# Re-slotting the score-bank rotation of an attention kernel: the max transposes and sum transposes move between the two halves of a step, with their copies, normalisations and expert banks

A Trainium2 kernel in raw Bass, reviewed for correctness before it was run.

## The reference

~~~python
import numpy as np
import jax
import jax.numpy as jnp
def _softmax(x, axis=-1):
    return jax.nn.softmax(x, axis=axis)
def _gelu(x):
    return jax.nn.gelu(x, approximate=True)
def _silu(x):
    return jax.nn.silu(x)
def _sigmoid(x):
    return jax.nn.sigmoid(x)
def _layernorm(x, axis=-1, eps=1e-05):
    m = jnp.mean(x, axis=axis, keepdims=True)
    v = jnp.var(x, axis=axis, keepdims=True)
    return (x - m) / jnp.sqrt(v + eps)
def _scatter_add(tgt, idx, src, axis=0):
    return tgt.at[idx].add(src)
def _segment_sum(src, seg, n):
    return jax.ops.segment_sum(src, seg, n)
kernel_name = 'mk_adaln_d1_jaxref_r8_dbde34'
def setup_inputs(seed: int=0):
    np.random.seed(seed)
    _w = jnp.asarray
    def _L0_attn_setup():
        import jax, jax.numpy as jnp
        import numpy as np
        D_MODEL = 128
        NUM_HEADS = 16
        D_K = D_MODEL // NUM_HEADS
        ROPE_THETA = 10000.0
        def _apply_rope(t):
            S, dk = (t.shape[-2], t.shape[-1])
            inv_freq = 1.0 / ROPE_THETA ** (jnp.arange(0, dk, 2) / dk)
            angles = jnp.outer(jnp.arange(S), inv_freq)
            cos = jnp.repeat(jnp.cos(angles), 2, axis=-1).astype(t.dtype)
            sin = jnp.repeat(jnp.sin(angles), 2, axis=-1).astype(t.dtype)
            t_even = t[..., 0::2]
            t_odd = t[..., 1::2]
            t_rot = jnp.stack([-t_odd, t_even], axis=-1).reshape(t.shape)
            return t * cos + t_rot * sin
        key = jax.random.key(seed)
        kx, kq, kk, kv, ko = jax.random.split(key, 5)
        B, S = (4, 256)
        std = (2.0 / (D_MODEL + D_MODEL)) ** 0.5
        def w(k):
            return jax.random.truncated_normal(k, -3.0, 3.0, (D_MODEL, D_MODEL), jnp.float32) * std
        return {'x': jax.random.normal(kx, (B, S, D_MODEL), jnp.float32), 'Wq': w(kq), 'Wk': w(kk), 'Wv': w(kv), 'Wo': w(ko)}
    _L0_attn_in = _L0_attn_setup()
    def _L0_ffn_setup():
        import jax, jax.numpy as jnp
        import numpy as np
        B, S, D, T = (4, 512, 128, 8)
        key = jax.random.key(seed)
        k1, k2, k3, k4 = jax.random.split(key, 4)
        x = jax.random.normal(k1, (B, S, D), dtype=jnp.float32)
        tile_sigs = jax.random.normal(k2, (T, D), dtype=jnp.float32)
        bound = 1.0 / np.sqrt(D)
        W = jax.random.uniform(k3, (T, D, D), minval=-bound, maxval=bound, dtype=jnp.float32)
        b = jax.random.uniform(k4, (T, D), minval=-bound, maxval=bound, dtype=jnp.float32)
        return {'x': x, 'tile_sigs': tile_sigs, 'W': W, 'b': b}
    _L0_ffn_in = _L0_ffn_setup()
    _L0_c = _w((lambda *s: np.random.randn(*s).astype(np.float32) * 0.05)(2, 128))
    _L0_wmod = _w((lambda *s: np.random.randn(*s).astype(np.float32) * 0.05)(128, 6 * 128) * 128 ** (-0.5))
    _d = {'L0_attn_x': _L0_attn_in['x'], 'L0_attn_Wq': _L0_attn_in['Wq'], 'L0_attn_Wk': _L0_attn_in['Wk'], 'L0_attn_Wv': _L0_attn_in['Wv'], 'L0_attn_Wo': _L0_attn_in['Wo'], 'L0_ffn_tile_sigs': _L0_ffn_in['tile_sigs'], 'L0_ffn_W': _L0_ffn_in['W'], 'L0_ffn_b': _L0_ffn_in['b'], 'L0_c': _L0_c, 'L0_wmod': _L0_wmod}
    _x0 = _d['L0_attn_x']
    _d['L0_attn_x'] = jax.random.normal(jax.random.fold_in(jax.random.key(seed), 1), (2, 1024, 128), dtype=_x0.dtype)
    del _x0
    return _d
def reference(L0_attn_x, L0_attn_Wq, L0_attn_Wk, L0_attn_Wv, L0_attn_Wo, L0_ffn_tile_sigs, L0_ffn_W, L0_ffn_b, L0_c, L0_wmod):
    def _L0_attn_ref(x, Wq, Wk, Wv, Wo):
        import jax, jax.numpy as jnp
        import numpy as np
        D_MODEL = 128
        NUM_HEADS = 16
        D_K = D_MODEL // NUM_HEADS
        ROPE_THETA = 10000.0
        def _apply_rope(t):
            S, dk = (t.shape[-2], t.shape[-1])
            inv_freq = 1.0 / ROPE_THETA ** (jnp.arange(0, dk, 2) / dk)
            angles = jnp.outer(jnp.arange(S), inv_freq)
            cos = jnp.repeat(jnp.cos(angles), 2, axis=-1).astype(t.dtype)
            sin = jnp.repeat(jnp.sin(angles), 2, axis=-1).astype(t.dtype)
            t_even = t[..., 0::2]
            t_odd = t[..., 1::2]
            t_rot = jnp.stack([-t_odd, t_even], axis=-1).reshape(t.shape)
            return t * cos + t_rot * sin
        B, S, D = x.shape
        H, dk = (NUM_HEADS, D_K)
        q = jnp.einsum('bsi,io->bso', x, Wq).reshape(B, S, H, dk).swapaxes(1, 2)
        k = jnp.einsum('bsi,io->bso', x, Wk).reshape(B, S, H, dk).swapaxes(1, 2)
        v = jnp.einsum('bsi,io->bso', x, Wv).reshape(B, S, H, dk).swapaxes(1, 2)
        q = _apply_rope(q)
        k = _apply_rope(k)
        scores = jnp.einsum('bhqd,bhkd->bhqk', q, k) / dk ** 0.5
        causal = jnp.tril(jnp.ones((S, S), dtype=bool))
        scores = jnp.where(causal, scores, -jnp.inf)
        attn = jax.nn.softmax(scores, axis=-1)
        out = jnp.einsum('bhqk,bhkd->bhqd', attn, v)
        out = out.swapaxes(1, 2).reshape(B, S, D)
        return jnp.einsum('bsi,io->bso', out, Wo)
    def _L0_ffn_ref(x, tile_sigs, W, b):
        import jax, jax.numpy as jnp
        import numpy as np
        B, S, D, T = (4, 512, 128, 8)
        scores = jnp.einsum('bsd,td->bst', x, jnp.sign(tile_sigs))
        idx = jnp.argmax(scores, axis=-1)
        all_out = jnp.einsum('bsd,tde->bste', x, W) + b[None, None]
        out = jnp.take_along_axis(all_out, idx[:, :, None, None], axis=2)
        return out[:, :, 0, :]
    x = L0_attn_x
    mod = (_silu(L0_c) @ L0_wmod).reshape(L0_c.shape[0], 6, 1, -1)
    sa, ca, ga, sb, cb, gb = (mod[:, 0], mod[:, 1], mod[:, 2], mod[:, 3], mod[:, 4], mod[:, 5])
    ga = (2 * (ga >= 0) - 1) * jnp.maximum(jnp.abs(ga), 0.25)
    gb = (2 * (gb >= 0) - 1) * jnp.maximum(jnp.abs(gb), 0.25)
    h = _layernorm(x, axis=-1) * (1 + ca) + sa
    x = x + ga * _L0_attn_ref(h, L0_attn_Wq, L0_attn_Wk, L0_attn_Wv, L0_attn_Wo)
    h = _layernorm(x, axis=-1) * (1 + cb) + sb
    x = x + gb * _L0_ffn_ref(h, L0_ffn_tile_sigs, L0_ffn_W, L0_ffn_b)
    return x
_drawn_inputs = setup_inputs
def setup_inputs(seed=0):
    import zlib
    import numpy as np
    out = dict(_drawn_inputs(seed))
    spreads = {}
    factors = {'L0_ffn_b': 4.694}
    for name, (base, spread) in spreads.items():
        noise = np.random.default_rng([zlib.crc32(name.encode()), seed]).standard_normal(out[name].shape)
        drawn = base * np.exp(spread * noise) if base else spread * noise
        out[name] = jnp.asarray(drawn.astype(out[name].dtype))
    for name, factor in factors.items():
        out[name] = (out[name] * factor).astype(out[name].dtype)
    return out
~~~

## The kernel before

This version passed the check below.

Parts that the change does not touch are left out, as marked.

~~~python
from contextlib import ExitStack
import numpy as np
import concourse.bass as bass
from concourse import mybir
F32 = mybir.dt.float32
BF16 = mybir.dt.bfloat16
ALU = mybir.AluOpType
ACT = mybir.ActivationFunctionType
AX_X = mybir.AxisListType.X
P = 128
BATCH, SEQ, D = 2, 1024, 128
HEADS = 16
DK = D // HEADS
EXPERTS = 8
TILES = SEQ // P
CHUNK = 512
CT = CHUNK // P
GH = 4
GROUPS = BATCH * HEADS // GH
GPB = HEADS // GH
SCALE = float(DK) ** -0.5
EPS = 1e-5
COMBOS = 6
TAKEN_BY = ((slice(0, 3), slice(3, 6, 2), slice(4, 5)), (slice(2, 5), slice(0, 6, 5), slice(1, 2)))
SROWS = COMBOS * DK
ZROWS = 96
MROW = ZROWS
VW = 32
NEG = -1.0e30
def max_items():
    hi = [("diag", h, (i,)) for i in (4, 6) for h in (0, 1)]
    hi += [("wide", h, (6, 4)) for h in (0, 1)] + [("wide", h, (7, 5)) for h in (0, 1)]
    hi += [("two", h, (5, 4, 7, 4)) for h in (0, 1)]
    hi += [("full", h, (i, pr)) for i in range(4, 8) for pr in (0, 1) for h in (0, 1)]
    lo = [("diag", h, (i,)) for i in (0, 2) for h in (0, 1)]
    lo += [("wide", h, (2, 0)) for h in (0, 1)] + [("wide", h, (3, 1)) for h in (0, 1)]
    lo += [("two", h, (1, 0, 3, 0)) for h in (0, 1)]
    return hi, lo
HI, LO = max_items()
ITEMS = HI + LO
NI, NHI = len(ITEMS), len(HI)
STEPS = [(1, j) for j in range(8)] + [(0, j) for j in range(4)]
NS = len(STEPS)
PRING = 3
RING = 3
SLOTS = []
for _k in range(NS):
    SLOTS += [(_k, 0), (_k, 1)] + {1: ["max_low"], 3: ["sums_low"], 9: ["max_high"], 11: ["sums_high"]}.get(_k, [])
assert len(SLOTS) % 2 == 0 and NI % RING == 0
SHARE = [(1, 1, 1, 1), (0, 1, 1, 1), (0, 1, 2, 1), (0, 1, 2, 1), (0, 1, 2, 1), (0, 1, 1, 1), (0, 1, 1, 0), (0, 1, 1, 0),
         (0, 1, 1, 1), (0, 1, 1, 1), (0, 1, 1, 0), (0, 1, 1, 0)]
assert sum(map(sum, SHARE)) == NI and NS % PRING == 0
NORM_AT = sum(map(sum, SHARE[:4]))
LAG = 2
def held_by(engine, always, count, *waits):
    counts = [(s, n if isinstance(n, int) else engine.to_reg(n)) for s, n in waits]
    engine.wait_ge(always, count)
    for s, n in counts:
        engine.wait_ge(s, n)
def rope_tables():
    inv = (1.0 / np.float32(10000.0) ** (np.arange(0, DK, 2, dtype=np.float32) / np.float32(DK))).astype(np.float32)
    ang = np.outer(np.arange(SEQ, dtype=np.float32), inv).astype(np.float32)
    cos = np.repeat(np.cos(ang), 2, axis=-1)
    sin = np.repeat(np.sin(ang), 2, axis=-1)
    sin[:, 0::2] *= -1.0
    both = np.stack([cos, sin]).astype(np.float32).reshape(2, TILES, P, DK)
    return np.ascontiguousarray(both.transpose(2, 0, 1, 3))
def adaln_block_kernel(nc, x, wq, wk, wv, wo, sigs, w_ffn, b_ffn, cond, wmod, rope, out):
    x_t = x.rearrange("b (t p) d -> p (b t) d", p=P)
    out_t = out.rearrange("b (t p) d -> p (b t) d", p=P)
    parts_dram = nc.dram_tensor("parts_dram", (2, GROUPS * GH, DK, COMBOS, SEQ), BF16).ap()
    with ExitStack() as ctx:
        def sb(name, shape, dt=F32):
            return ctx.enter_context(nc.sbuf_tensor(name, shape, dt))
        def psum(name, shape):
            return ctx.enter_context(nc.psum_tensor(name, shape, F32))
        def sem(name):
            return ctx.enter_context(nc.semaphore(name))
        st = psum("st", [P, 4, CHUNK])
        ring = psum("ring", [P, RING, CHUNK])
        pv = psum("pv", [P, CHUNK])
        ident = sb("ident", [P, P])
        ident_bf = sb("ident_bf", [P, P], BF16)
# ... lines 84 to 161 left out
        xh_ready, xt_full, ht_ready = sem("xh_ready"), sem("xt_full"), sem("ht_ready")
        qk_full, v_full, v_read, rot_ready, roped_ready = sem("qk_full"), sem("v_full"), sem("v_read"), sem("rot_ready"), sem("roped_ready")
        qkt_full, part1, res1, part2, part3 = sem("qkt_full"), sem("part1"), sem("res1"), sem("part2"), sem("part3")
        parts_out = [sem(f"parts_out{c}") for c in range(4)]
        kq_in = [[sem(f"kq_in{p}{h}") for h in range(2)] for p in range(2)]
        m_in = [[sem(f"m_in{p}{h}") for h in range(2)] for p in range(2)]
        s_full, s_free = sem("s_full"), sem("s_free")
        rmax_ready, msplit, mparts_ready = sem("rmax_ready"), sem("msplit"), sem("mparts_ready")
        mtp_full, mt_ready = sem("mtp_full"), sem("mt_ready")
        st_full, p_ready, masked, pv_done, vg_ready = sem("st_full"), sem("p_ready"), sem("masked"), sem("pv_done"), sem("vg_ready")
        u_ready, ut_full, rden_done, att_ready = sem("u_ready"), sem("ut_full"), sem("rden_done"), sem("att_ready")
        at_full, at_ready, wo_full, x2_ready = sem("at_full"), sem("at_ready"), sem("wo_full"), sem("x2_ready")
        stats2, aggr2, var2, rstd2, xh2_ready = sem("stats2"), sem("aggr2"), sem("var2"), sem("rstd2"), sem("xh2_ready")
        xt2_full, h2t_ready, sc_full, route, oh_ready = sem("xt2_full"), sem("h2t_ready"), sem("sc_full"), sem("route"), sem("oh_ready")
        oht_full, oht_ready, bias_full = sem("oht_full"), sem("oht_ready"), sem("bias_full")
        x2b_ready, y_full, acc_step, scaled_done = sem("x2b_ready"), sem("y_full"), sem("acc_step"), sem("scaled_done")
        pool_sum, fin_pool, out_done = sem("pool_sum"), sem("fin_pool"), sem("out_done")
        gates_ready = sem("gates_ready")
        y_banks = [st[:, 0, :], st[:, 1, :], st[:, 3, :], ring[:, 2, :], pv[:], st[:, 2, :]]
        def first_bank(what):
            return 2 * (SLOTS.index(what) % 2)
        def max_bank(hl):
            b = first_bank("max_high" if hl else "max_low")
            return st[0:GH * 3 * CT, b, 0:64].bitcast(BF16)
        def sums_bank(c):
            return st[:, first_bank("sums_high" if c else "sums_low"), :]
        def y_tile(n):
            return 2 * (n % 2) + (n // 2) % 2, n // 4
        def qk_bank(c, ten):
            return ring[:, ten, :] if c < 3 else st[:, ten, :]
        block = ctx.enter_context(nc.Block())
        @block.sync
        def _(sp):
            def load_x(c):
                sp.dma_start(x_sb[:, CT * c:CT * c + CT, :], x_t[:, CT * c:CT * c + CT, :]).then_inc(x_in[c], 16)
            load_x(0)
            sp.dma_start(small[32:32 + EXPERTS, :], sigs).then_inc(small_in, 16)
            for n, w in enumerate((wq, wk, wv)):
                sp.dma_start(wqkv[:, D * n:D * n + D], w).then_inc(wqkv_in, 16)
            load_x(1)
            sp.dma_start(rope_sb[:], rope).then_inc(rope_in, 16)
            load_x(2)
            load_x(3)
            sp.dma_start(wo_sb[:], wo).then_inc(late_in, 16)
            sp.dma_start(wffn[:], w_ffn.rearrange("t d e -> d t e")).then_inc(late_in, 16)
# ... lines 207 to 223 left out
            def load_maxima(a, par, hl):
                sp.wait_ge(mt_ready, 2 * (2 * a + par) + (1 if hl else 2))
                sp.dma_start(qs[par][MROW:MROW + 3, hl, :, :], mt[par][hl][:]).then_inc(m_in[par][hl], 16)
            for c in range(2):
# ... lines 228 to 237 left out
            for c in range(2, 4):
                sp.wait_ge(parts_out[c], 16 * 6)
            def group(a, par, loads, more):
                u = 2 * a + par
                load_maxima(a, par, 0)
                if loads:
                    held_by(sp, x_in[0], 16, (st_full, 2 * NS * u + 16))
                    load_stacks(a + 1, par, 1)
                if more:
                    load_maxima(a + par, 1 - par, 1)
                if loads:
                    held_by(sp, x_in[0], 16, (st_full, 2 * NS * (u + 1)))
                    load_stacks(a + 1, par, 0)
            group(0, 0, True, True)
# ... lines 252 to 257 left out
            for e in range(4):
                sp.wait_ge(acc_step, 16 * (e + 1) if e < 3 else 80)
                if e < 3:
                    sp.wait_ge(fin_pool, e + 1)
# ... lines 262 to 264 left out
        def _(pe):
            pe.wait_ge(const_done, 1)
            pe.wait_ge(small_in, 32)
            pe.transpose(ring[:, 0, 0:BATCH], small[0:BATCH, :], ident[0:BATCH, 0:BATCH])
            pe.transpose(st[:, 0, 0:EXPERTS], small[32:32 + EXPERTS, :], ident[32:32 + EXPERTS, 32:32 + EXPERTS]).then_inc(small_full, 1)
            def modulation():
                pe.wait_ge(dve_c, 8)
# ... lines 272 to 286 left out
            def projections(c):
# ... lines 288 to 290 left out
                for t in range(CT):
                    if c >= 2:
                        pe.wait_ge(rot_ready, 2 * (c - 2) + t // 2 + 1)
                    last = pe.matmul(st[:, 2 * (c % 2) + t // 2, 2 * D * (t % 2):2 * D * (t % 2 + 1)], ht[:, P * t:P * t + P],
                                     wqkv[:, 0:2 * D], start=True, stop=True)
                    if t % 2:
                        last.then_inc(qk_full, 1)
                pe.wait_ge(v_read, c)
                for t in range(CT):
                    last = pe.matmul(pv[:, P * t:P * t + P], ht[:, P * t:P * t + P], wqkv[:, 2 * D:3 * D], start=True, stop=True)
                last.then_inc(v_full, 1)
            def qk_transposes(c):
# ... lines 303 to 321 left out
            def max_item(a, par, n):
# ... lines 323 to 328 left out
                pe.wait_ge(s_free, NI * (2 * a + par) + n + 1)
                bank = ring[:, n % RING, :]
                def mm(col, pair, i, j, w, start=True, stop=True):
                    return pe.matmul(bank[:, col:col + P * w], q[0:ZROWS, i // CT, 2 * pair + half, P * (i % CT):P * (i % CT) + P],
                                     k[0:ZROWS, j // CT, 2 * pair + half, P * (j % CT):P * (j % CT + w)], start=start, stop=stop)
                if kind == "diag":
                    pe.matmul(bank, ident_bf[:], causal_bf[:].rearrange("p m k -> p (m k)"), start=True, stop=False)
                for pair in range(2):
                    if kind == "diag":
                        for m in range(2):
                            last = mm(P * (2 * m + pair), pair, what[0] + m, what[0] + m, 1, start=False, stop=(pair == 1 and m == 1))
                    elif kind == "wide":
                        last = mm(2 * P * pair, pair, what[0], what[1], 2)
                    elif kind == "two":
                        for m in range(2):
                            last = mm(P * (2 * m + pair), pair, what[2 * m], what[2 * m + 1], 1)
                    elif what[1] == pair:
                        last = mm(0, pair, what[0], 0, 4)
                last.then_inc(s_full, 1)
            def slot_free(u, what, first, more):
                p = SLOTS.index(what) - 2
                while p >= 0 and SLOTS[p] == ("sums_low" if first else None if more else "max_high"):
                    p -= 2
                if p < 0:
                    if first:
                        return mt_ready, 1
                    return (att_ready, 2 * u - 1) if p == -1 else (p_ready, 2 * NS * u + 2)
                if SLOTS[p] == "max_low":
                    return mt_ready, 2 * u + 2
                if SLOTS[p] == "sums_low":
                    return att_ready, 2 * u
                if SLOTS[p] == "max_high":
                    return mt_ready, 2 * u + 3
                k, pair = SLOTS[p]
                return p_ready, 2 * NS * u + 2 * k + pair + 3
            def max_transpose(a, par, hl, *slot_wait):
                held_by(pe, const_done, 1, (mparts_ready, 2 * (2 * a + par) + (1 if hl else 2)), *slot_wait)
                pe.transpose(max_bank(hl), msp[hl][:].rearrange("p k s i -> p (k s i)"), ident_bf[:]).then_inc(mtp_full, 1)
            def score_unit(a, par, k, pair, first, more):
                c, j = STEPS[k]
                u = 2 * a + par
                if k == 0 and pair == 0:
                    pe.wait_ge(m_in[par][1], 16 * (a + 1))
                if k == 8 and pair == 0:
                    pe.wait_ge(m_in[par][0], 16 * (a + 1))
                pe.wait_ge(*slot_free(u, (k, pair), first, more))
                off = max(0, P * j - CHUNK * c)
                for half in range(2):
                    slot = 2 * pair + half
                    last = pe.matmul(st[:, first_bank((k, pair)) + half, off:CHUNK], ks[par][:, j // CT, slot, P * (j % CT):P * (j % CT) + P],
                                     qs[par][:, c, slot, off:CHUNK], start=True, stop=True)
                last.then_inc(st_full, 1)
            def weighted_sum(a, par, k):
# ... lines 382 to 388 left out
                if P * j >= CHUNK * c:
                    pe.wait_ge(masked, 8 * u + (k - 4) + 1)
                pe.wait_ge(p_ready, 2 * NS * u + 2 * k + 2 + 2)
                for s in range(GH):
                    last = pe.matmul(pv[VW * s:VW * s + VW, off:CHUNK], vg[par][:, j, s, :], prob[k % PRING][:, s, off:CHUNK],
                                     start=(j == 0), stop=(j == (7 if c else 3)))
                last.then_inc(pv_done, 1)
            def sum_transposes(u, c):
                pe.wait_ge(u_ready, 2 * u + (2 - c))
                for t in range(CT):
                    last = pe.transpose(sums_bank(c)[:, P * t:P * t + P], uo[c][:, P * t:P * t + P], ident[:])
                last.then_inc(ut_full, 1)
            def out_transposes(e):
                if e == 0:
                    pe.wait_ge(s_free, RING + NI * GROUPS)
                pe.wait_ge(att_ready, 8 if e < 2 else 16)
                pe.wait_ge(h2t_ready, e)
                for t in range(CT):
                    last = pe.transpose(ring[:, 0, P * t:P * t + P], att[:, CT * (e % 2) + t, GPB * (e // 2):GPB * (e // 2) + GPB, :].rearrange("p g e -> p (g e)"), ident[:])
                last.then_inc(at_full, 1)
            def out_projection(e):
# ... lines 410 to 412 left out
                for t in range(CT):
                    last = pe.matmul(ring[:, 1, P * t:P * t + P], att_t[:, P * t:P * t + P], wo_g[:, e // 2, :], start=True, stop=True)
                last.then_inc(wo_full, 1)
            def norm_transposes(e):
# ... lines 417 to 419 left out
                for t in range(CT):
                    last = pe.transpose(ring[:, 0, P * t:P * t + P], xh[:, t, :], ident[:])
                last.then_inc(xt2_full, 1)
            def routing_scores(e):
                pe.wait_ge(h2t_ready, e + 1)
                pe.wait_ge(x2b_ready, e)
                for t in range(CT):
                    last = pe.matmul(ring[:, 1, EXPERTS * t:EXPERTS * (t + 1)], h2t[e][:, P * t:P * t + P], sign_t[:], start=True, stop=True)
                last.then_inc(sc_full, 1)
            def choice_transpose(e):
                pe.wait_ge(oh_ready, e + 1)
                if e < 3:
                    pe.wait_ge(at_ready, e + 2)
                pe.transpose(ring[:, 0, 0:P], onehot[e][:].rearrange("p t e -> p (t e)"), ident[:]).then_inc(oht_full, 1)
            def chosen_bias(e):
                pe.wait_ge(oht_ready, e + 1)
                if e < 3:
                    pe.wait_ge(x2_ready, e + 2)
                pe.matmul(ring[:, 1, :], onehot_t[:], bias_g[:, e // 2, :, :].rearrange("p t e -> p (t e)"), start=True, stop=True).then_inc(bias_full, 1)
            def experts(e, *which):
                for n in which:
                    t, half = y_tile(n)
                    m = 8 * e + n
                    if m >= len(y_banks):
                        before = m - len(y_banks)
                        if before >= 24:
                            pe.wait_ge(acc_step, 48 + 8 * ((before - 24) // 2 + 1))
                        elif n % 2:
                            pe.wait_ge(scaled_done, 4 * (before // 2 + 1))
                        else:
                            pe.wait_ge(acc_step, 16 * (before // 8) + 8 * ((before % 8) // 4 + 1))
                    pe.matmul(y_banks[m % len(y_banks)], h2t[e][:, P * t:P * t + P],
                              wffn_g[:, e // 2, 4 * half:4 * half + 4, :].rearrange("p t e -> p (t e)"), start=True, stop=True).then_inc(y_full, 1)
            def group(a, par, first, more):
                u = 2 * a + par
                na, npar = a + par, 1 - par
                n = 0
                def items(count):
                    nonlocal n
                    for _ in range(count if more else 0):
                        max_item(na, npar, n)
                        n += 1
                for k in range(NS):
                    items(SHARE[k][0])
                    score_unit(a, par, k, 0, first, more)
                    items(SHARE[k][1])
                    if k >= LAG:
                        weighted_sum(a, par, k - LAG)
                    elif not first:
                        weighted_sum(a + par - 1, 1 - par, NS + k - LAG)
                    items(SHARE[k][2])
                    score_unit(a, par, k, 1, first, more)
                    items(SHARE[k][3])
                    if k == 1:
                        max_transpose(a, par, 0, slot_free(u, "max_low", first, more))
                    if k == 3 and not first:
                        pe.wait_ge(*slot_free(u, "sums_low", first, more))
                        sum_transposes(u - 1, 0)
                    if k == 9 and more:
                        max_transpose(na, npar, 1, slot_free(u, "max_high", first, more))
                    if k == 11:
                        pe.wait_ge(*slot_free(u, "sums_high", first, more))
                        sum_transposes(u, 1)
                    if not more:
                        if k == 1:
                            out_transposes(0)
                        if k == 3:
                            out_projection(0)
                        if k == 6:
                            norm_transposes(0)
                        if k == 7:
                            out_transposes(1)
                        if k == 8:
                            routing_scores(0)
                        if k == 9:
                            out_projection(1)
                        if k == 10:
                            choice_transpose(0)
                        if k == 11:
                            chosen_bias(0)
            pe.sem_inc(pv_done, PRING)
# ... lines 501 to 503 left out
            for n in range(NI):
                if n == 2:
                    qk_transposes(3)
                if n == NHI + 6:
                    pe.wait_ge(res1, 8)
                    pe.wait_ge(rot_ready, 8)
                    pe.wait_ge(v_read, 4)
                    max_transpose(0, 0, 1)
                max_item(0, 0, n)
            group(0, 0, True, True)
# ... lines 514 to 516 left out
            group(3, 1, False, False)
            for k in range(NS - LAG, NS):
                weighted_sum(3, 1, k)
            experts(0, 0, 1)
            pe.wait_ge(att_ready, 15)
            sum_transposes(7, 0)
            for e in range(1, 5):
                experts(e - 1, *((0, 1, 2) if e > 1 else (2,)))
                if e < 4:
                    norm_transposes(e)
                experts(e - 1, 3)
                if e == 1:
                    pe.wait_ge(u_ready, 16)
                    pe.wait_ge(att_ready, 16)
                if e < 3:
                    out_transposes(e + 1)
# ... lines 533 to 544 left out
        def _(act):
# ... lines 546 to 552 left out
            def normed(c):
                b = c // 2
                act.wait_ge(xt_full, c + 1)
                if c:
                    act.wait_ge(v_full, c)
                nc.scalar.activation(ht[:], ring[:, 2, :], ACT.Identity, bias=mod_t[:, 0, b:b + 1], scale=mod_t[:, 1, b:b + 1]).then_inc(ht_ready, 1)
            def copy_v(c):
                b = c // 2
                act.wait_ge(v_full, c + 1)
                nc.scalar.copy(v_tok[:, GPB * b:GPB * b + GPB, CT * (c % 2):CT * (c % 2) + CT, :].rearrange("p g t e -> p t g e"),
                               pv[:].rearrange("p (t g e) -> p t g e", t=CT, g=GPB)).then_inc(v_read, 1)
            def first_parts(c):
                for ten in range(2):
# ... lines 566 to 576 left out
            for c in range(4):
# ... lines 578 to 581 left out
                if c < 2:
                    copy_v(c + 2)
            def copy_max(a, par, hl):
                u = 2 * a + par
                act.wait_ge(mtp_full, 2 * u + (1 if hl else 2))
                act.wait_ge(m_in[par][hl], 16 * a)
                nc.scalar.copy(mt[par][hl][:], max_bank(hl)).then_inc(mt_ready, 1)
            def probabilities(a, par, k, pair):
# ... lines 590 to 593 left out
                if pair == 0:
                    act.wait_ge(pv_done, NS * u + k + 1)
                act.wait_ge(st_full, 2 * NS * u + unit + 1)
                b0 = first_bank((k, pair))
                nc.scalar.activation(prob[k % PRING][:, 2 * pair:2 * pair + 2, off:CHUNK], st[:, b0:b0 + 2, off:CHUNK],
                                     ACT.Exp, scale=SCALE).then_inc(p_ready, 1)
            def copy_sums(u, c, first):
                act.wait_ge(pv_done, PRING + NS * u + (8 if c else 12))
                if not first:
                    act.wait_ge(ut_full, 2 * u - (1 if c else 0))
                nc.scalar.copy(uo[c][:], pv[:]).then_inc(u_ready, 1)
            def copy_heads(e):
                act.wait_ge(at_full, e + 1)
                act.wait_ge(wo_full, e)
                nc.scalar.copy(att_t[:], ring[:, 0, :]).then_inc(at_ready, 1)
            def modulated(e):
                act.wait_ge(xt2_full, e + 1)
                nc.scalar.activation(h2t[e][:], ring[:, 0, :], ACT.Identity, bias=mod_t[:, 2, e // 2:e // 2 + 1], scale=mod_t[:, 3, e // 2:e // 2 + 1]).then_inc(h2t_ready, 1)
            def copy_choice(e):
                act.wait_ge(oht_full, e + 1)
                act.wait_ge(bias_full, e)
                nc.scalar.copy(onehot_t[:], ring[:, 0, 0:P]).then_inc(oht_ready, 1)
            def scaled_outputs(e, n):
                t, half = y_tile(n)
                act.wait_ge(y_full, 8 * e + n + 1)
                act.wait_ge(oh_ready, e + 1)
                if e >= 2:
                    act.wait_ge(fin_pool, e - 1)
                for q in range(4):
                    k = 4 * half + q
                    slot = (8 * (t - 2) + k) * P
                    nc.scalar.activation(prob[e % 2][:, slot // CHUNK, slot % CHUNK:slot % CHUNK + P],
                                         y_banks[(8 * e + n) % len(y_banks)][:, P * q:P * q + P], ACT.Identity,
                                         scale=onehot[e][:, t, k:k + 1]).then_inc(scaled_done, 1)
            def group(a, par, first, more):
                u = 2 * a + par
                for k in range(NS):
                    probabilities(a, par, k, 0)
                    if not more:
                        if k == 3:
                            copy_heads(0)
                        if k == 7:
                            modulated(0)
                        if k == 8:
                            copy_heads(1)
                        if k == 11:
                            copy_choice(0)
                    if k == 1 and not first:
                        copy_sums(u - 1, 0, False)
                    if k == 2:
                        copy_max(a, par, 0)
                    if k == 9:
                        copy_sums(u, 1, first)
                    if k == 10 and more:
                        copy_max(a + par, 1 - par, 1)
                    probabilities(a, par, k, 1)
            act.sem_inc(p_ready, 2)
            copy_max(0, 0, 1)
            group(0, 0, True, True)
            with act.Fori(0, 3) as it:
                group(it, 1, False, True)
                group(it + 1, 0, False, True)
            group(3, 1, False, False)
            copy_sums(7, 0, False)
            act.wait_ge(pv_done, PRING + NS * GROUPS)
            for e in range(1, 4):
                scaled_outputs(e - 1, 1)
                modulated(e)
                scaled_outputs(e - 1, 3)
                if e < 3:
                    copy_heads(e + 1)
                scaled_outputs(e - 1, 5)
                copy_choice(e)
                scaled_outputs(e - 1, 7)
        @block.vector
        def _(dve):
# ... lines 670 to 679 left out
            dve.wait_ge(small_full, 1)
            nc.vector.tensor_copy(cond_t[:], ring[:, 0, 0:BATCH]).then_inc(dve_c, 1)
            nc.vector.tensor_scalar(sig_neg[:], st[:, 0, 0:EXPERTS], 0.0, None, ALU.is_lt).then_inc(dve_c, 1)
            dve.wait_ge(dve_c, 2)
            nc.vector.scalar_tensor_tensor(out=sign_t[:], in0=st[:, 0, 0:EXPERTS], scalar=0.0, in1=sig_neg[:],
                                           op0=ALU.is_gt, op1=ALU.subtract).then_inc(dve_c, 1)
            dve.wait_ge(exp_c, 2)
# ... lines 687 to 738 left out
            dve.wait_ge(gate_full, 1)
            nc.vector.tensor_copy(gate_raw[:].rearrange("p g d -> p (g d)"), ring[:, 1, :]).then_inc(gate_raw_ready, 1)
            front_norm(1)
            dve.wait_ge(rope_in, 16)
# ... lines 743 to 749 left out
            def max_item(a, par, n):
# ... lines 751 to 765 left out
                elif kind == "two":
                    i0, i1 = what[0] - t0, what[2] - t0
                    last = nc.vector.tensor_reduce(pmax[:, hl, half:GH:2, i0:i1 + 1:i1 - i0, 2].rearrange("p s i -> p i s"),
                                                   bank.rearrange("p (i a k) -> p i a k", i=2, a=2), AX_X, ALU.max)
                else:
                    last = nc.vector.tensor_reduce(to(what[0], what[1], 3), bank, AX_X, ALU.max)
                last.then_inc(s_free, 1)
            def row_max(a, par, hl):
                v = 2 * a + par
                dve.wait_ge(s_free, RING + NI * v + (NHI if hl else NI))
                dve.wait_ge(mparts_ready, 2 * v + (1 if hl else 2) - (1 if hl else 2) ) if isinstance(a, int) and v == 0 else \
                    dve.wait_ge(mparts_ready, 2 * (v - 1) + (1 if hl else 2))
                nc.vector.tensor_reduce(rmax[hl][:], pmax[:, hl, :, :, :], AX_X, ALU.max).then_inc(rmax_ready, 1)
            def normalise(u, c):
                dve.wait_ge(ut_full, 2 * u + (2 - c))
                sums = sums_bank(c).rearrange("p (t s e) -> p t s e", t=CT, s=GH)
# ... lines 782 to 784 left out
                nc.vector.tensor_tensor(out_ap.rearrange("p t (s d) -> p t s d", s=GH), sums[:, :, :, 0:DK],
                                        rden[c][:].rearrange("p t (s o) -> p t s o", o=1).broadcast_to([P, CT, GH, DK]), ALU.mult).then_inc(att_ready, 1)
            def add_attention(e):
                dve.wait_ge(wo_full, e + 1)
                nc.vector.tensor_tensor(x2[e][:].rearrange("p t d -> p (t d)"), x_sb[:, CT * e:CT * e + CT, :].rearrange("p t d -> p (t d)"),
                                        ring[:, 1, :], ALU.add).then_inc(x2_ready, 1)
                dve.wait_ge(x2_ready, e + 1)
                moments(e, x2[e], stats2, aggr2, var2)
            def second_norm(e):
                dve.wait_ge(xt2_full, e)
                norm(e, x2[e], rstd2, xh2_ready)
            def routing(e):
                dve.wait_ge(sc_full, e + 1)
                sv = ring[:, 1, 0:CT * EXPERTS].rearrange("p (t e) -> p t e", t=CT)
                nc.vector.tensor_reduce(smax[:], sv, AX_X, ALU.max).then_inc(route, 1)
                dve.wait_ge(route, 4 * e + 1)
# ... lines 801 to 808 left out
            def add_bias(e):
                dve.wait_ge(bias_full, e + 1)
                x2_flat = x2[e][:].rearrange("p t d -> p (t d)")
                nc.vector.tensor_tensor(x2_flat, x2_flat, ring[:, 1, :], ALU.add).then_inc(x2b_ready, 1)
            def add_experts(e, half):
                if half == 0:
                    dve.wait_ge(x2b_ready, e + 1)
                    dve.wait_ge(oh_ready, e + 1)
                for q in range(4):
                    for t in range(2):
                        n, k = 4 * half + 2 * t, 4 * half + q
                        if q == 0:
                            dve.wait_ge(y_full, 8 * e + n + 1)
                        if k:
                            dve.wait_ge(acc_step, 16 * e + 2 * k + t - 1)
                        nc.vector.scalar_tensor_tensor(out=x2[e][:, t, :], in0=y_banks[(8 * e + n) % len(y_banks)][:, P * q:P * q + P],
                                                       scalar=onehot[e][:, t, k:k + 1], in1=x2[e][:, t, :], op0=ALU.mult, op1=ALU.add).then_inc(acc_step, 1)
            def group(a, par, first, more):
                u = 2 * a + par
                na, npar = a + par, 1 - par
                for n in range(NI):
                    if more:
                        max_item(na, npar, n)
                    elif n == 0:
                        add_attention(0)
                    if n == NORM_AT and not first:
                        normalise(u - 1, 0)
                        if not more:
                            second_norm(0)
                    if n == NHI - 1 and more:
                        row_max(na, npar, 1)
                if more:
                    row_max(na, npar, 0)
                else:
                    routing(0)
                    add_attention(1)
                    second_norm(1)
                normalise(u, 1)
            dve.sem_inc(s_free, RING)
            dve.wait_ge(const_done, 2)
            for n in range(NI):
                if n == 6:
                    split(3)
                max_item(0, 0, n)
                if n == NHI - 1:
                    row_max(0, 0, 1)
            row_max(0, 0, 0)
            group(0, 0, True, True)
            with dve.Fori(0, 3) as it:
                group(it, 1, False, True)
                group(it + 1, 0, False, True)
            group(3, 1, False, False)
            normalise(7, 0)
            add_bias(0)
            for e in range(1, 4):
                add_experts(e - 1, 0)
                routing(e)
                if e < 3:
                    add_attention(e + 1)
                add_experts(e - 1, 1)
                if e < 3:
# ... lines 870 to 872 left out
            for n in range(0, 8, 2):
                for q in range(4):
                    for i in range(2):
# ... lines 876 to 878 left out
                        step = 48 + 4 * n + 2 * q + i
                        dve.wait_ge(acc_step, step - 1 if q else 48 + 4 * n)
                        x2_tile = x2[3][:, t, :]
                        nc.vector.scalar_tensor_tensor(out=x2_tile, in0=y_banks[(24 + n + i) % len(y_banks)][:, P * q:P * q + P],
                                                       scalar=onehot[3][:, t, 4 * half + q:4 * half + q + 1], in1=x2_tile,
                                                       op0=ALU.mult, op1=ALU.add).then_inc(acc_step, 1)
        @block.gpsimd
        def _(pool):
# ... lines 887 to 898 left out
            def as_pairs(stack):
                return stack[:].rearrange("p c s t -> p (c s t)").bitcast(F32)
            minus_ones = float(np.frombuffer(np.array([0xBF80BF80], np.uint32).tobytes(), np.float32)[0])
            def clear(i):
# ... lines 903 to 977 left out
            def mask(a, par, k):
# ... lines 979 to 982 left out
                nc.gpsimd.affine_select(out=d, in_=d, compare_op=ALU.is_ge, fill=0.0, base=0,
                                        pattern=[[0, GH], [1, P]], channel_multiplier=-1).then_inc(masked, 1)
            def group(a, par, first, more):
                u = 2 * a + par
                if not first:
# ... lines 988 to 1024 left out
_INS = ["L0_attn_x", "L0_attn_Wq", "L0_attn_Wk", "L0_attn_Wv", "L0_attn_Wo", "L0_ffn_tile_sigs", "L0_ffn_W", "L0_ffn_b",
        "L0_c", "L0_wmod"]
def kernel(**inputs):
# ... lines 1028 to 1031 left out
    for name in _INS:
        a = np.ascontiguousarray(inputs[name])
        arrays[f"in_{name}"] = a
        args.append(nc.dram_tensor(f"in_{name}", a.shape, mybir.dt.from_np(a.dtype), kind="ExternalInput").ap())
    tables = rope_tables()
    arrays["in_rope"] = tables
    args.append(nc.dram_tensor("in_rope", tables.shape, F32, kind="ExternalInput").ap())
    out = nc.dram_tensor("out_x", (BATCH, SEQ, D), F32, kind="ExternalOutput").ap()
# ... lines 1040 to 1043 left out
~~~

## The change

The four `st` PSUM banks are used as two alternating pairs by score units, max transposes and sum transposes. The change puts those extra transposes between the two score units of a step, at k = 2, 3, 9 and 10, so that their evacuation overlaps the following score unit. ScalarE copies the maxima right after the first probabilities of the step. VectorE normalises at matching points of its item loop, and the expert banks are derived from the bank that the low sums take.

~~~diff
--- before.py
+++ after.py
@@ -44,14 +44,14 @@
 PRING = 3
 RING = 3
 SLOTS = []
 for _k in range(NS):
-    SLOTS += [(_k, 0), (_k, 1)] + {1: ["max_low"], 3: ["sums_low"], 9: ["max_high"], 11: ["sums_high"]}.get(_k, [])
+    SLOTS += [(_k, 0)] + {2: ["max_low"], 3: ["sums_low"], 9: ["max_high"], 10: ["sums_high"]}.get(_k, []) + [(_k, 1)]
 assert len(SLOTS) % 2 == 0 and NI % RING == 0
 SHARE = [(1, 1, 1, 1), (0, 1, 1, 1), (0, 1, 2, 1), (0, 1, 2, 1), (0, 1, 2, 1), (0, 1, 1, 1), (0, 1, 1, 0), (0, 1, 1, 0),
          (0, 1, 1, 1), (0, 1, 1, 1), (0, 1, 1, 0), (0, 1, 1, 0)]
 assert sum(map(sum, SHARE)) == NI and NS % PRING == 0
-NORM_AT = sum(map(sum, SHARE[:4]))
+NORM_LOW, NORM_HIGH = sum(map(sum, SHARE[:3])) + sum(SHARE[3][:2]), sum(map(sum, SHARE[:10])) + sum(SHARE[10][:2])
 LAG = 2
 def held_by(engine, always, count, *waits):
     counts = [(s, n if isinstance(n, int) else engine.to_reg(n)) for s, n in waits]
     engine.wait_ge(always, count)
@@ -176,16 +176,17 @@
         oht_full, oht_ready, bias_full = sem("oht_full"), sem("oht_ready"), sem("bias_full")
         x2b_ready, y_full, acc_step, scaled_done = sem("x2b_ready"), sem("y_full"), sem("acc_step"), sem("scaled_done")
         pool_sum, fin_pool, out_done = sem("pool_sum"), sem("fin_pool"), sem("out_done")
         gates_ready = sem("gates_ready")
-        y_banks = [st[:, 0, :], st[:, 1, :], st[:, 3, :], ring[:, 2, :], pv[:], st[:, 2, :]]
         def first_bank(what):
             return 2 * (SLOTS.index(what) % 2)
         def max_bank(hl):
             b = first_bank("max_high" if hl else "max_low")
             return st[0:GH * 3 * CT, b, 0:64].bitcast(BF16)
         def sums_bank(c):
             return st[:, first_bank("sums_high" if c else "sums_low"), :]
+        _low = first_bank("sums_low")
+        y_banks = [st[:, (_low + i) % 4, :] for i in (2, 3, 1)] + [ring[:, 2, :], pv[:], st[:, _low, :]]
         def y_tile(n):
             return 2 * (n % 2) + (n // 2) % 2, n // 4
         def qk_bank(c, ten):
             return ring[:, ten, :] if c < 3 else st[:, ten, :]
@@ -351,15 +352,17 @@
                     p -= 2
                 if p < 0:
                     if first:
                         return mt_ready, 1
-                    return (att_ready, 2 * u - 1) if p == -1 else (p_ready, 2 * NS * u + 2)
+                    return p_ready, 2 * NS * u + (2 if p == -1 else 1)
                 if SLOTS[p] == "max_low":
                     return mt_ready, 2 * u + 2
                 if SLOTS[p] == "sums_low":
                     return att_ready, 2 * u
                 if SLOTS[p] == "max_high":
                     return mt_ready, 2 * u + 3
+                if SLOTS[p] == "sums_high":
+                    return att_ready, 2 * u + 1
                 k, pair = SLOTS[p]
                 return p_ready, 2 * NS * u + 2 * k + pair + 3
             def max_transpose(a, par, hl, *slot_wait):
                 held_by(pe, const_done, 1, (mparts_ready, 2 * (2 * a + par) + (1 if hl else 2)), *slot_wait)
@@ -461,26 +464,26 @@
                         n += 1
                 for k in range(NS):
                     items(SHARE[k][0])
                     score_unit(a, par, k, 0, first, more)
+                    if k == 2:
+                        max_transpose(a, par, 0, slot_free(u, "max_low", first, more))
+                    if k == 3 and not first:
+                        pe.wait_ge(*slot_free(u, "sums_low", first, more))
+                        sum_transposes(u - 1, 0)
+                    if k == 9 and more:
+                        max_transpose(na, npar, 1, slot_free(u, "max_high", first, more))
+                    if k == 10:
+                        pe.wait_ge(*slot_free(u, "sums_high", first, more))
+                        sum_transposes(u, 1)
                     items(SHARE[k][1])
                     if k >= LAG:
                         weighted_sum(a, par, k - LAG)
                     elif not first:
                         weighted_sum(a + par - 1, 1 - par, NS + k - LAG)
                     items(SHARE[k][2])
                     score_unit(a, par, k, 1, first, more)
                     items(SHARE[k][3])
-                    if k == 1:
-                        max_transpose(a, par, 0, slot_free(u, "max_low", first, more))
-                    if k == 3 and not first:
-                        pe.wait_ge(*slot_free(u, "sums_low", first, more))
-                        sum_transposes(u - 1, 0)
-                    if k == 9 and more:
-                        max_transpose(na, npar, 1, slot_free(u, "max_high", first, more))
-                    if k == 11:
-                        pe.wait_ge(*slot_free(u, "sums_high", first, more))
-                        sum_transposes(u, 1)
                     if not more:
                         if k == 1:
                             out_transposes(0)
                         if k == 3:
@@ -628,8 +631,12 @@
             def group(a, par, first, more):
                 u = 2 * a + par
                 for k in range(NS):
                     probabilities(a, par, k, 0)
+                    if k == 2:
+                        copy_max(a, par, 0)
+                    if k == 9 and more:
+                        copy_max(a + par, 1 - par, 1)
                     if not more:
                         if k == 3:
                             copy_heads(0)
                         if k == 7:
@@ -639,14 +646,10 @@
                         if k == 11:
                             copy_choice(0)
                     if k == 1 and not first:
                         copy_sums(u - 1, 0, False)
-                    if k == 2:
-                        copy_max(a, par, 0)
                     if k == 9:
                         copy_sums(u, 1, first)
-                    if k == 10 and more:
-                        copy_max(a + par, 1 - par, 1)
                     probabilities(a, par, k, 1)
             act.sem_inc(p_ready, 2)
             copy_max(0, 0, 1)
             group(0, 0, True, True)
@@ -830,21 +833,23 @@
                     if more:
                         max_item(na, npar, n)
                     elif n == 0:
                         add_attention(0)
-                    if n == NORM_AT and not first:
+                    if n == NORM_HIGH:
+                        if not more:
+                            routing(0)
+                            add_attention(1)
+                        normalise(u, 1)
+                    if n == NORM_LOW and not first:
                         normalise(u - 1, 0)
                         if not more:
                             second_norm(0)
                     if n == NHI - 1 and more:
                         row_max(na, npar, 1)
                 if more:
                     row_max(na, npar, 0)
                 else:
-                    routing(0)
-                    add_attention(1)
                     second_norm(1)
-                normalise(u, 1)
             dve.sem_inc(s_free, RING)
             dve.wait_ge(const_done, 2)
             for n in range(NI):
                 if n == 6:
~~~

## The check

The check is the build for the chip, then a run in the instruction-level simulator with its race detector on. The run must end, and the outputs must be finite and agree with the reference within bounds. The ways it can end:

A. it passes
B. a data race: two accesses to the same memory (SBUF, PSUM or DRAM) that nothing orders, a PSUM bank conflict among them
C. a semaphore race: a wait that different increments can meet, or an increment or clear that is not ordered with a wait and can change what the wait sees
D. deadlock or hang: instructions wait on each other for ever, whether the build finds the cycle, the simulator stops, or the run times out
E. NaN or inf turns up in an output or on the way
F. wrong values: finite, but they differ from the reference by more than the check allows
G. a read of memory that was never written or still holds another tile's data, or an access out of bounds
H. the build refuses the kernel: no space, an operand or instruction that the hardware rules do not allow, or a check of the builder such as low-precision accumulation
I. the chip stops the program with an error

## The review, before the run

**Slots.** The new list has 28 entries: `max_low` 5, `sums_low` 8, `max_high` 21, `sums_high` 24, and (11,0), (11,1) at 26, 27. Even entries use banks 0 and 1, odd entries banks 2 and 3. Both maxima therefore sit in bank 2 and both sums in bank 0. PE emission order follows the list.

**Bank reuse.** After `act.sem_inc(p_ready, 2)`, unit (k, pair) of group u leaves `p_ready` at 24u+2k+pair+3.
- (0,0) follows the previous (11,0), which gives 24u+1; (0,1) follows (11,1), which gives 24u+2. The new `(2 if p == -1 else 1)` matches.
- `max_low` waits for (1,1), and (3,0) waits for `mt_ready` 2u+2.
- `sums_low` waits for (2,1), and (4,0) waits for `att_ready` 2u. In the first group (4,0) skips back to (2,1).
- `max_high` waits for (8,1), and (10,0) waits for `mt_ready` 2u+3. In the last group (10,0) skips to (8,1).
- `sums_high` waits for (9,1), and (11,0) waits for `att_ready` 2u+1 through the new branch.

**Counts.** `mt_ready` and `mtp_full` are 1 before group 0, then 2u+2 and 2u+3. `u_ready`, `ut_full` and `att_ready` reach 2u at the low sums and 2u+1 at the high sums. NORM_LOW is 12 and NORM_HIGH is 33, so VectorE keeps that order although the HIGH branch is written first.

**Deadlock, ordinary groups.**
- The low sum transposes come after 11 items. VectorE needs items 11 and 12 before normalising, and PE issues both at k=3, ahead of (4,0).
- The high sum transposes come after 32 items. Items 32 and 33 are issued at k=10, ahead of (11,0), which needs the normalisation.
- At k=9 ScalarE does `probabilities(9,0)`, `copy_max`, `copy_sums`, then (9,1). PE issues (9,0), the max transpose, `weighted_sum(7)`, then (9,1). The orders agree.
- Row max for high needs item 25, which PE issues at k=7.

**Deadlock, last group.** `normalise(7, 1)` now follows `routing(0)` and `add_attention(1)`. These need `sc_full` (k=8) and `wo_full` 2 (k=9), both issued before (11,0). `second_norm(1)` moves behind it and is needed only by the later `norm_transposes(1)`. (4,0) needs `normalise(6, 0)` behind `add_attention(0)`, and `out_projection(0)` is issued at the end of k=3.

**Start.** The first high max transpose now lands in bank 2, last used by projections of chunk 3. PE waits `rot_ready` 8 and `res1` 8 first. The transposes of chunk 3 also depend on the roped data taken from those banks. (0,1) then waits `mt_ready` 1.

**Tail.** `y_banks` becomes st2, st3, st1, ring2, pv, st0. Experts 0 and 1 write st2 and st3 with no wait of their own. The preceding `weighted_sum(3, 1, 11)` waits for `p_ready` 24·7+26, which is the last probability. Expert 2 on st1 is covered by the same wait. `sum_transposes(7, 0)` uses st0. Expert 5 takes st0 only after `att_ready` 16, as it did with the old bank.

**Other buffers.** `uo`, `mt`, `msp` and `qs` keep their own waits. Both maxima copies still follow the earlier loads through `m_in`. PE writes, ScalarE reads and VectorE reads fall in different banks wherever they overlap. Shapes, dtypes and arithmetic are unchanged, and the PSUM rules on banks are met.

**Least trusted.** The Pool order is not shown. The high max transpose now precedes (9,1), so the Pool engine must produce the high `mparts_ready` without first doing `mask` for k=9, which needs (9,1). If that split came after mask 9, PE and Pool would wait on each other. The row maximum is available near k=7, and a split after mask 9 would already have stalled PE in the old code. A place after mask 7 or 8 is far more likely, and it is safe.

A 83%, B 4%, C 2%, D 8%, E 0.5%, F 1%, G 0.5%, H 1%, I 0%.

Forecast: A

## The result

The version passed the check.

## An earlier try

An earlier version of this change gave wrong values:

~~~text
output 0 (2, 1024, 128): relative error 1.168e+00 (under 2e-2 is asked for); farthest at (0, 121, 8): 116.79476165771484 for -1.0459660291671753
~~~

From that version to this one:

~~~diff
--- before.py
+++ after.py
@@ -171,26 +171,27 @@
         st_full, p_ready, masked, pv_done, vg_ready = sem("st_full"), sem("p_ready"), sem("masked"), sem("pv_done"), sem("vg_ready")
         u_ready, ut_full, rden_done, att_ready = sem("u_ready"), sem("ut_full"), sem("rden_done"), sem("att_ready")
         at_full, at_ready, wo_full, x2_ready = sem("at_full"), sem("at_ready"), sem("wo_full"), sem("x2_ready")
         stats2, aggr2, var2, rstd2, xh2_ready = sem("stats2"), sem("aggr2"), sem("var2"), sem("rstd2"), sem("xh2_ready")
         xt2_full, h2t_ready, sc_full, route, oh_ready = sem("xt2_full"), sem("h2t_ready"), sem("sc_full"), sem("route"), sem("oh_ready")
         oht_full, oht_ready, bias_full = sem("oht_full"), sem("oht_ready"), sem("bias_full")
         x2b_ready, y_full, acc_step, scaled_done = sem("x2b_ready"), sem("y_full"), sem("acc_step"), sem("scaled_done")
         pool_sum, fin_pool, out_done = sem("pool_sum"), sem("fin_pool"), sem("out_done")
         gates_ready = sem("gates_ready")
-        y_banks = [st[:, 0, :], st[:, 1, :], st[:, 3, :], ring[:, 2, :], pv[:], st[:, 2, :]]
         def first_bank(what):
             return 2 * (SLOTS.index(what) % 2)
         def max_bank(hl):
             b = first_bank("max_high" if hl else "max_low")
             return st[0:GH * 3 * CT, b, 0:64].bitcast(BF16)
         def sums_bank(c):
             return st[:, first_bank("sums_high" if c else "sums_low"), :]
+        _low = first_bank("sums_low")
+        y_banks = [st[:, (_low + i) % 4, :] for i in (2, 3, 1)] + [ring[:, 2, :], pv[:], st[:, _low, :]]
         def y_tile(n):
             return 2 * (n % 2) + (n // 2) % 2, n // 4
         def qk_bank(c, ten):
             return ring[:, ten, :] if c < 3 else st[:, ten, :]
         block = ctx.enter_context(nc.Block())
         @block.sync
         def _(sp):
             def load_x(c):
                 sp.dma_start(x_sb[:, CT * c:CT * c + CT, :], x_t[:, CT * c:CT * c + CT, :]).then_inc(x_in[c], 16)
~~~

## Which parts matter

Each of these was run through the same check:

- the change without its part at lines 180 to 188 (from `y_banks = [st[:, 0, :], st[:, 1, :], st[:, 3, :], ring[:, 2, :], pv[:]`) of the kernel before: gave wrong values ("output 0 (2, 1024, 128): relative error 1.168e+00 (under 2e-2 is asked for); farthest at (0, 121, 8): 116.79476165771484 for -1.0459660291671753")
- the change without its part at lines 465 to 482 (from `items(SHARE[k][1])`) of the kernel before: deadlocked ("DeadlockException: Deadlock detected! / simulate(): machine quiescent with 24 timeline(s) still parked — deadlock: /   core 0 I-141: parked on SemWait { wait: SyncWait { sync_type: semaphore, id: 156, ant_name: Some("st_full"), wait_mode: sem_ge_imm, wait_value: Some(24), wait_reg: None }, receive_overhead_ns: 0 }")

## Why

**Expert banks against the low sums.** The evidence decides this place. In the new `SLOTS`, `sums_low` has index 8, so `first_bank` gives bank 0. In the old list it had index 9, which gave bank 2.

In the tail, PE issues `experts(0, 0, 1)`, then `pe.wait_ge(att_ready, 15)`, then `sum_transposes(7, 0)`. With the old `y_banks`, expert tile 0 goes to `st[:, 0, :]`, and the transposes then overwrite that bank. On VectorE, `normalise(7, 0)` and `add_bias(0)` come before `add_experts(0, 0)`. By then `y_full` has already counted tile 0, so VectorE adds attention sums as if they were expert outputs.

Every access in that sequence is ordered, so the race detector has nothing to report there; the comparison with the reference reported it. The earlier try and the run without the `y_banks` part gave the same error, farthest at (0, 121, 8). Token 121 lies in tile 0 of chunk 0, and `y_tile(0)` is `(0, 0)`, which agrees.

The final line derives the banks from `_low = first_bank("sums_low")`. This gives st2, st3, st1, ring 2, pv and st0, so the bank of the low sums comes last. With `_low` equal to 2 the same formula gives the old list back. Expert tile 5 is the first to take st0. The printed code issues tiles 0 to 3 of chunk 0 before `pe.wait_ge(att_ready, 16)`, so tile 5 comes after that wait.

Tiles 0 and 1 have no wait of their own. The preceding `weighted_sum(3, 1, 11)` waits for `p_ready` 168+22+4 = 194. That is the last probability, hence the last read of st2 and st3 in the groups.

**PE order against the slot list.** The new `slot_free` makes (11, 0), at index 26, wait for `sums_high` at index 24, through `return att_ready, 2 * u + 1`. PE therefore has to issue `sum_transposes(u, 1)` before (11, 0), and the new code issues it at k = 10.

With the old PE placement kept, the code order on PE is (11, 0) first and `sum_transposes(0, 1)` after (11, 1). The waiter, (11, 0), needs `att_ready` 1. VectorE adds that in `normalise(0, 1)`, which waits for `ut_full` 1, and `ut_full` comes from the later transposes on PE. The cycle closes in group 0.

By this count `st_full` stops at 22, so ScalarE would park on 23. The reported wait for 24 fits SP's `(st_full, 2 * NS * (u + 1))` with u = 0. The message does not name the engine.

**The matching moves on ScalarE and VectorE.** (10, 0) now waits for `mt_ready` 2u+3. ScalarE copies that maximum at k = 9, before `probabilities(10, 0)`. At its old place ScalarE would wait for the scores of (10, 0) first, and the two engines would lock (not run).

`normalise(u, 1)` runs at item 33, which PE issues during k = 10. At its old place, after the loop, it would need items 34 and 35. PE issues those after (11, 0), so this would lock as well (not run).

**Wrap into the next group.** (0, 0) waits for `p_ready` 24u+1 and (0, 1) for 24u+2. These are the previous group's (11, 0) and (11, 1). Keeping the old `att_ready` wait for p = -1 would, by the printed waits, leave the read of (11, 1) unordered with the new write (not run).

**Not settled.** The Pool lines that make `mparts_ready` are left out. The pass shows that their order does not lock with the earlier max transpose, but not which line ensures it. No run isolates the `slot_free`, ScalarE or VectorE parts.

## On a chip

The PSUM page of the Trainium skill says that two engines on one bank and quadrant at once raise an error and can return wrong data on the chip. The bank waits counted above and the clean run under the race detector speak against that, but nothing shown was run on a chip. Nothing shown gives the speed of the new order either.

## The review in hindsight

The forecast was right. The steps that decided it were the index count for the 28 slots, the check that "Items 32 and 33 are issued at k=10, ahead of (11,0), which needs the normalisation", and the tail, where "`sum_transposes(7, 0)` uses st0" was set against the new bank list. The run without the `y_banks` part broke at the last of these places. The run with the old PE order broke at (11, 0), which the review covered with "PE emission order follows the list"; items 32 and 33 stay ahead of (11, 0) in that run too.

One step carries less than it seems to. On Pool the review argued that "a split after mask 9 would already have stalled PE in the old code". In the old order the max transpose followed (9, 1), so such a wait would only have cost time and the old version would still have passed. That argument makes the placement likely but does not exclude a deadlock. The review did keep the place as its least trusted and gave D 8%. The run closed the doubt.

The review also noted that the bank list changed without saying what the old list would have done. Expert tile 0 lost under the low sums was the strongest reason for that part of the change.

## What to carry to other kernels

When a slot list decides banks by parity, a hand-written bank list elsewhere that uses the same banks can depend on it. Recount those lists after a reorder, because an overwrite that is fully ordered is no data race and can show up as nothing but wrong values. When a wait moves to an earlier unit, check that the same engine issues the producer's input before that unit. The run that kept the old PE order deadlocked because the unit waited for work placed behind it.
